# Order of the token-row evacuation and the last shared-expert rows on the scalar engine, and the semaphore waits of the combine matmuls, in the mixture phase

A Trainium2 kernel in raw Bass, reviewed for correctness before it was run.

## The reference

~~~python
import numpy as np
import jax
import jax.numpy as jnp
def _softmax(x, axis=-1):
    return jax.nn.softmax(x, axis=axis)
def _gelu(x):
    return jax.nn.gelu(x, approximate=True)
def _silu(x):
    return jax.nn.silu(x)
def _sigmoid(x):
    return jax.nn.sigmoid(x)
def _layernorm(x, axis=-1, eps=1e-05):
    m = jnp.mean(x, axis=axis, keepdims=True)
    v = jnp.var(x, axis=axis, keepdims=True)
    return (x - m) / jnp.sqrt(v + eps)
def _scatter_add(tgt, idx, src, axis=0):
    return tgt.at[idx].add(src)
def _segment_sum(src, seg, n):
    return jax.ops.segment_sum(src, seg, n)
kernel_name = 'mk_xattn_ffn_d1_seqx_r8_006601'
def setup_inputs(seed: int=0):
    np.random.seed(seed)
    _w = jnp.asarray
    def _rec_inputs():
        import jax
        import jax.numpy as jnp
        _rk = jax.random.key(seed)
        x = 7.22e-05 + 1 * jax.random.normal(jax.random.fold_in(_rk, 1), (16, 128, 256), jnp.float32)
        _lenS = 128 - jax.random.randint(jax.random.fold_in(_rk, 7), (16,), 0, max(1, 128 // 4) + 1, jnp.int32)
        _lenS2 = 128 - jax.random.randint(jax.random.fold_in(_rk, 8), (16,), 0, max(1, 128 // 4) + 1, jnp.int32)
        _ctx_1024P = jax.random.normal(jax.random.fold_in(_rk, 11), (16, 16, 128), jnp.float32)
        _ctx_1024c = jax.random.dirichlet(jax.random.fold_in(_rk, 511), 0.3 * jnp.ones((16,), jnp.float32), (16, 128))
        _ctx_1024t = jnp.einsum('bsk,bkd->bsd', _ctx_1024c, _ctx_1024P)
        _ctx_1024t = _ctx_1024t * jax.lax.rsqrt(jnp.mean(jnp.square(_ctx_1024t)) + 1e-12) * 0.953939
        ctx_1024 = -1.39393e-06 + 0.999914 * (_ctx_1024t + 0.3 * jax.random.normal(jax.random.fold_in(_rk, 611), (16, 128, 128), jnp.float32))
        fside_BxSx2_0 = jax.random.uniform(jax.random.fold_in(_rk, 12), (16, 128, 2), jnp.float32, 0.0, 0.999707)
        return (x, ctx_1024, fside_BxSx2_0)
    x, ctx_1024, fside_BxSx2_0 = _rec_inputs()
    def _L0_xattn_setup():
        import jax, jax.numpy as jnp
        import numpy as np
        DIM = 256
        CTX_DIM = 128
        N_HEADS = 32
        HEAD_DIM = DIM // N_HEADS
        POS_DIM = 2
        B, N, CTXN = (2, 256, 256)
        ROPE_BASE = 10000.0
        def apply_axial_rope(x, pos):
            b, n, h, d = x.shape
            p = pos.shape[-1]
            dpa = d // p
            half = dpa // 2
            freqs = ROPE_BASE ** (-jnp.arange(half, dtype=x.dtype) / half)
            ang = pos[..., :, None] * freqs
            cos = jnp.cos(ang)[:, :, None, :, :]
            sin = jnp.sin(ang)[:, :, None, :, :]
            xr = x.reshape(b, n, h, p, half, 2)
            x1, x2 = (xr[..., 0], xr[..., 1])
            out = jnp.stack([x1 * cos - x2 * sin, x1 * sin + x2 * cos], axis=-1)
            return out.reshape(b, n, h, d)
        key = jax.random.key(seed)
        ks = jax.random.split(key, 8)
        x = jax.random.normal(ks[0], (B, N, DIM), jnp.float32)
        ctx = jax.random.normal(ks[1], (B, CTXN, CTX_DIM), jnp.float32)
        pos_map = jax.random.uniform(ks[2], (B, N, POS_DIM), jnp.float32)
        ctx_pos_map = jax.random.uniform(ks[3], (B, CTXN, POS_DIM), jnp.float32)
        Wq = jax.random.normal(ks[4], (DIM, DIM), jnp.float32) / np.sqrt(DIM)
        Wkv = jax.random.normal(ks[5], (CTX_DIM, 2 * DIM), jnp.float32) / np.sqrt(CTX_DIM)
        Wout = jax.random.normal(ks[6], (DIM, DIM), jnp.float32) / np.sqrt(DIM)
        bout = jnp.zeros((DIM,), jnp.float32)
        return {'x': x, 'ctx': ctx, 'pos_map': pos_map, 'ctx_pos_map': ctx_pos_map, 'Wq': Wq, 'Wkv': Wkv, 'Wout': Wout, 'bout': bout}
    _L0_xattn_all = _L0_xattn_setup()
    _L0_xattn_in = {k: v for k, v in _L0_xattn_all.items() if k in ('Wq', 'Wkv', 'Wout', 'bout')}
    del _L0_xattn_all
    def _L0_ffn_setup():
        import jax, jax.numpy as jnp
        import numpy as np
        B, S, H = (1, 128, 256)
        I = 176
        E = 32
        K = 6
        G = 8
        TG = 3
        NSH = 2
        SCALE = 16.0
        C = 48
        def _moe_forward(x3, gate_w, w_gate_up, w_down, ws_gate_up, ws_down):
            b, s, h = x3.shape
            x = x3.reshape(-1, h)
            T = x.shape[0]
            logits = x @ gate_w.T
            grouped = logits.reshape(T, G, E // G)
            group_scores = jnp.max(grouped, axis=-1)
            _, group_idx = jax.lax.top_k(group_scores, TG)
            group_keep = jnp.zeros((T, G), bool).at[jnp.arange(T)[:, None], group_idx].set(True)
            masked = jnp.where(group_keep[..., None], grouped, 0.0)
            scores = masked.reshape(T, E)
            probs = jax.nn.softmax(scores.astype(jnp.float32), axis=-1)
            topk_w, topk_idx = jax.lax.top_k(probs, K)
            topk_w = topk_w * SCALE
            flat_e = topk_idx.reshape(-1)
            tok_idx = jnp.repeat(jnp.arange(T), K)
            oh = jax.nn.one_hot(flat_e, E, dtype=jnp.int32)
            pos = jnp.take_along_axis(jnp.cumsum(oh, axis=0) - 1, flat_e[:, None], axis=1)[:, 0]
            valid = pos < C
            slot = jnp.where(valid, flat_e * C + pos, E * C)
            buf = jnp.zeros((E * C + 1, h), x.dtype).at[slot].set(x[tok_idx])
            xb = buf[:E * C].reshape(E, C, h)
            gu = jnp.einsum('ech,ehf->ecf', xb, w_gate_up)
            g, u = jnp.split(gu, 2, axis=-1)
            act = jax.nn.silu(g) * u
            yb = jnp.einsum('eci,eih->ech', act, w_down)
            yflat = jnp.concatenate([yb.reshape(E * C, h), jnp.zeros((1, h), yb.dtype)], axis=0)
            y_pairs = yflat[slot].reshape(T, K, h)
            out = jnp.einsum('tk,tkh->th', topk_w.astype(x.dtype), y_pairs)
            gu_s = x @ ws_gate_up
            gs, us = jnp.split(gu_s, 2, axis=-1)
            out = out + jax.nn.silu(gs) * us @ ws_down
            return out.reshape(b, s, h)
        key = jax.random.key(seed)
        ks = jax.random.split(key, 6)
        s = 0.02
        return {'hidden_states': jax.random.normal(ks[0], (B, S, H), jnp.float32), 'gate_w': jax.random.normal(ks[1], (E, H), jnp.float32) * s, 'w_gate_up': jax.random.normal(ks[2], (E, H, 2 * I), jnp.float32) * s, 'w_down': jax.random.normal(ks[3], (E, I, H), jnp.float32) * s, 'ws_gate_up': jax.random.normal(ks[4], (H, 2 * I * NSH), jnp.float32) * s, 'ws_down': jax.random.normal(ks[5], (I * NSH, H), jnp.float32) * s}
    _L0_ffn_all = _L0_ffn_setup()
    _L0_ffn_in = {k: v for k, v in _L0_ffn_all.items() if k in ('gate_w', 'w_gate_up', 'w_down', 'ws_gate_up', 'ws_down')}
    del _L0_ffn_all
    return {'x': x, 'ctx_1024': ctx_1024, 'fside_BxSx2_0': fside_BxSx2_0, 'L0_xattn_Wq': _L0_xattn_in['Wq'], 'L0_xattn_Wkv': _L0_xattn_in['Wkv'], 'L0_xattn_Wout': _L0_xattn_in['Wout'], 'L0_xattn_bout': _L0_xattn_in['bout'], 'L0_ffn_gate_w': _L0_ffn_in['gate_w'], 'L0_ffn_w_gate_up': _L0_ffn_in['w_gate_up'], 'L0_ffn_w_down': _L0_ffn_in['w_down'], 'L0_ffn_ws_gate_up': _L0_ffn_in['ws_gate_up'], 'L0_ffn_ws_down': _L0_ffn_in['ws_down']}
def reference(x, ctx_1024, fside_BxSx2_0, L0_xattn_Wq, L0_xattn_Wkv, L0_xattn_Wout, L0_xattn_bout, L0_ffn_gate_w, L0_ffn_w_gate_up, L0_ffn_w_down, L0_ffn_ws_gate_up, L0_ffn_ws_down):
    import jax
    import jax.numpy as jnp
    def _L0_xattn_ref(x, ctx, pos_map, ctx_pos_map, Wq, Wkv, Wout, bout):
        import jax, jax.numpy as jnp
        import numpy as np
        DIM = 256
        CTX_DIM = 128
        N_HEADS = 32
        HEAD_DIM = DIM // N_HEADS
        POS_DIM = 2
        B, N, CTXN = (2, 256, 256)
        ROPE_BASE = 10000.0
        def apply_axial_rope(x, pos):
            b, n, h, d = x.shape
            p = pos.shape[-1]
            dpa = d // p
            half = dpa // 2
            freqs = ROPE_BASE ** (-jnp.arange(half, dtype=x.dtype) / half)
            ang = pos[..., :, None] * freqs
            cos = jnp.cos(ang)[:, :, None, :, :]
            sin = jnp.sin(ang)[:, :, None, :, :]
            xr = x.reshape(b, n, h, p, half, 2)
            x1, x2 = (xr[..., 0], xr[..., 1])
            out = jnp.stack([x1 * cos - x2 * sin, x1 * sin + x2 * cos], axis=-1)
            return out.reshape(b, n, h, d)
        b, n, _ = x.shape
        ctx_n = ctx.shape[1]
        q = (x @ Wq).reshape(b, n, N_HEADS, HEAD_DIM)
        k, v = jnp.split(ctx @ Wkv, 2, axis=-1)
        k = k.reshape(b, ctx_n, N_HEADS, HEAD_DIM)
        v = v.reshape(b, ctx_n, N_HEADS, HEAD_DIM)
        q = apply_axial_rope(q, pos_map)
        k = apply_axial_rope(k, ctx_pos_map)
        scale = 1.0 / np.sqrt(HEAD_DIM).astype(np.float32)
        logits = jnp.einsum('bqhd,bkhd->bhqk', q, k) * scale
        w = jax.nn.softmax(logits, axis=-1)
        attn = jnp.einsum('bhqk,bkhd->bqhd', w, v)
        attn = attn.reshape(b, n, N_HEADS * HEAD_DIM)
        return attn @ Wout + bout
    def _L0_ffn_ref(hidden_states, gate_w, w_gate_up, w_down, ws_gate_up, ws_down):
        import jax, jax.numpy as jnp
        import numpy as np
        B, S, H = (1, 128, 256)
        I = 176
        E = 32
        K = 6
        G = 8
        TG = 3
        NSH = 2
        SCALE = 16.0
        C = 48
        def _moe_forward(x3, gate_w, w_gate_up, w_down, ws_gate_up, ws_down):
            b, s, h = x3.shape
            x = x3.reshape(-1, h)
            T = x.shape[0]
            logits = x @ gate_w.T
            grouped = logits.reshape(T, G, E // G)
            group_scores = jnp.max(grouped, axis=-1)
            _, group_idx = jax.lax.top_k(group_scores, TG)
            group_keep = jnp.zeros((T, G), bool).at[jnp.arange(T)[:, None], group_idx].set(True)
            masked = jnp.where(group_keep[..., None], grouped, 0.0)
            scores = masked.reshape(T, E)
            probs = jax.nn.softmax(scores.astype(jnp.float32), axis=-1)
            topk_w, topk_idx = jax.lax.top_k(probs, K)
            topk_w = topk_w * SCALE
            flat_e = topk_idx.reshape(-1)
            tok_idx = jnp.repeat(jnp.arange(T), K)
            oh = jax.nn.one_hot(flat_e, E, dtype=jnp.int32)
            pos = jnp.take_along_axis(jnp.cumsum(oh, axis=0) - 1, flat_e[:, None], axis=1)[:, 0]
            valid = pos < C
            slot = jnp.where(valid, flat_e * C + pos, E * C)
            buf = jnp.zeros((E * C + 1, h), x.dtype).at[slot].set(x[tok_idx])
            xb = buf[:E * C].reshape(E, C, h)
            gu = jnp.einsum('ech,ehf->ecf', xb, w_gate_up)
            g, u = jnp.split(gu, 2, axis=-1)
            act = jax.nn.silu(g) * u
            yb = jnp.einsum('eci,eih->ech', act, w_down)
            yflat = jnp.concatenate([yb.reshape(E * C, h), jnp.zeros((1, h), yb.dtype)], axis=0)
            y_pairs = yflat[slot].reshape(T, K, h)
            out = jnp.einsum('tk,tkh->th', topk_w.astype(x.dtype), y_pairs)
            gu_s = x @ ws_gate_up
            gs, us = jnp.split(gu_s, 2, axis=-1)
            out = out + jax.nn.silu(gs) * us @ ws_down
            return out.reshape(b, s, h)
        return _moe_forward(hidden_states, gate_w, w_gate_up, w_down, ws_gate_up, ws_down)
    x = x + _L0_xattn_ref(_layernorm(x, axis=-1), ctx_1024, fside_BxSx2_0, fside_BxSx2_0, L0_xattn_Wq, L0_xattn_Wkv, L0_xattn_Wout, L0_xattn_bout)
    x = x + _L0_ffn_ref(_layernorm(x, axis=-1), L0_ffn_gate_w, L0_ffn_w_gate_up, L0_ffn_w_down, L0_ffn_ws_gate_up, L0_ffn_ws_down)
    return x
_drawn_inputs = setup_inputs
def setup_inputs(seed=0):
    import zlib
    import numpy as np
    out = dict(_drawn_inputs(seed))
    spreads = {'L0_xattn_bout': (0.0, 0.1)}
    factors = {'L0_ffn_gate_w': 3.912,
     'L0_ffn_w_gate_up': 2.972,
     'L0_ffn_w_down': 2.91,
     'L0_ffn_ws_gate_up': 3.235,
     'L0_ffn_ws_down': 3.263}
    for name, (base, spread) in spreads.items():
        noise = np.random.default_rng([zlib.crc32(name.encode()), seed]).standard_normal(out[name].shape)
        drawn = base * np.exp(spread * noise) if base else spread * noise
        out[name] = jnp.asarray(drawn.astype(out[name].dtype))
    for name, factor in factors.items():
        out[name] = (out[name] * factor).astype(out[name].dtype)
    return out
~~~

## The kernel before

This version deadlocked:

~~~text
DeadlockException: Deadlock detected!
simulate(): machine quiescent with 25 timeline(s) still parked — deadlock:
  core 0 I-3191: parked on SemWait { wait: SyncWait { sync_type: semaphore, id: 225, ant_name: Some("ro_ok"), wait_mode: sem_ge_imm, wait_value: Some(16), wait_reg: None }, receive_overhead_ns: 0 }
  core 0 I-3365: parked on SemWait { wait: SyncWait { sync_type: semaphore, id: 228, ant_name: Some("dn_ok"), wait_mode: sem_ge_imm, wait_value: Some(13), wait_reg: None }, receive_overhead_ns: 35 }
  core 0 I-3367: parked on DeviceAcquire { device: Engine { engine: Pool, component: WAIT_STAGE }, role: OTHER, parts: DeviceParts { mask: 65535, mode: 0 } }
  core 0 I-3369: parked on DeviceAcquire { device: Engine { engine: Pool, component: WAIT_STAGE }, role: OTHER, parts: DeviceParts { mask: 65535, mode: 0 } }
  core 0 I-3371: parked on DeviceAcquire { device: Engine { engine: Pool, component: WAIT_STAGE }, role: OTHER, parts: DeviceParts { mask: 65535, mode: 0 } }
  core 0 I-3374: parked on DeviceAcquire { device: Engine { engine: Pool, component: WAIT_STAGE }, role: OTHER, parts: DeviceParts { mask: 65535, mode: 0 } }
  core 0 I-3619: parked on SemWait { wait: SyncWait { sync_type: semaphore, id: 224, ant_name: Some("dn_mm"), wait_mode: sem_ge_imm, wait_value: Some(13), wait_reg: None }, receive_overhead_ns: 4 }
[cut]
~~~

Parts that the change does not touch are left out, as marked.

~~~python
from contextlib import ExitStack
import numpy as np
import concourse.bass as bass
from concourse import mybir
ALU = mybir.AluOpType
ACT = mybir.ActivationFunctionType
AX = mybir.AxisListType
F32 = mybir.dt.float32
F16 = mybir.dt.float16
U32 = mybir.dt.uint32
P = 128
NB, D, DC = 16, 256, 128
NH, HD = 32, 8
QUADS, SLOT = NH // 4, 32
DK = D // P
MAXROW = 3 * HD
HALF = SLOT // 2
SCALE = float(1.0 / np.sqrt(np.float32(HD)))
EPS = 1e-5
TWO_PI = 6.283185
BIG = 12582912.0
NE, INNER, TOPK, CAP = 32, 176, 6, 48
GROUPS, TOPG = 8, 3
SHARED = 2 * INNER
ROUTE_SCALE = 16.0
WUP = 64.0
RESIDENT = 10
IH = INNER // 2
T = NB * P
NPAIR, LANE = NE // 2, 64
GANG = 4
USED = LANE + CAP
FIND = 8
# ... lines 34 to 42 left out
def build(nc, x, ctx_in, pos, wq, wkv, wout, bout, gate_w, w_gu, w_dn, ws_gu, ws_dn, out):
    with ExitStack() as es:
        def keep(name, shape, dt=F32):
            return es.enter_context(nc.sbuf_tensor(name, shape, dt))
        def sem(name):
            return es.enter_context(nc.semaphore(name))
        X = keep("X", [P, NB, D])
# ... lines 50 to 88 left out
class Ahead:
# ... lines 90 to 113 left out
    PARTS = DK + 2
def attention(nc, sem, X, identf, st2, ring, ahead, x, ctx_in, pos, wq, wkv, wout, bout):
    with ExitStack() as es:
        def sb(name, shape, dt=F32):
            return es.enter_context(nc.sbuf_tensor(name, shape, dt))
        POS = sb("POS", [P, NB, 2])
        WQ = sb("WQ", [P, DK, D])
        WKV = sb("WKV", [P, 2 * D])
        WO = sb("WO", [P, DK, D])
        BO = sb("BO", [P, D])
        identh = sb("identh", [P, P], F16)
        CT = [sb(f"CT{i}", [P, DC]) for i in range(2)]
# ... lines 126 to 134 left out
        V = [sb(f"V{i}", [P, NH * SLOT + SLOT]) for i in range(2)]
# ... lines 136 to 139 left out
        OT = sb("OT", [P, 4, P])
# ... lines 141 to 150 left out
        RC = sb("RC", [P, NB, 4, 2])
        RS = sb("RS", [P, NB, 4, 2])
        bank = [es.enter_context(nc.psum_tensor(f"bank{i}", [P, 512], F32)) for i in range(8)]
# ... lines 154 to 553 left out
def mixture(nc, sem, X, identf, st2, ring, ahead, out):
    G4, R = 4, CAP // 4
    FC = [(0, 128), (128, 128), (256, SHARED - 256)]
    SPLIT = [(c, a, b) for c in range(DK) for a, b in ((0, 0), (0, 1), (1, 0))]
    AHEAD = 3
    HB = 6
    H_STORED = [16 * len(range(i, NB // 2, HB // 2)) for i in range(HB // 2)]
    ROW = D + NE
    SAME = [sum(GANG - i for i in range(j)) * P for j in range(GANG + 1)]
    YW = 5
    with ExitStack() as es:
        def sb(name, shape, dt=F32):
            return es.enter_context(nc.sbuf_tensor(name, shape, dt))
        table = nc.dram_tensor("table", (T, ROW), F32, kind="Internal").ap()
        gw, WSG, WSD, zero, gw_in, w2_in = ahead.gw, ahead.WSG, ahead.WSD, ahead.zero, ahead.gw_in, ahead.w2_in
        acc = nc.dram_tensor("acc", (T + GANG * P, D), F32, kind="Internal").ap()
# ... lines 570 to 625 left out
        bank = [es.enter_context(nc.psum_tensor(f"mbank{i}", [P, 512], F32)) for i in range(8)]
        GU, TB, LG = bank[0:4], bank[5:7], bank[7]
        DN = bank[4], bank[7]
        XB = bank[5], bank[0], bank[6], bank[1]
        EB, YB, ET = bank[0:2], bank[3:5], bank[5:7]
        ZB = bank[2], bank[7]
# ... lines 632 to 644 left out
        dn_ok, ro_in = sem("dn_ok"), sem("ro_in")
        eup_mm, es_ok, ea_ok, eaT_mm, eaT_ok, y_mm, ys_ok = (sem(n) for n in ("eup_mm", "es_ok", "ea_ok", "eaT_mm", "eaT_ok", "y_mm", "ys_ok"))
        sum_in, yw_ok = sem("sum_in"), sem("yw_ok")
        add_in = [sem(f"add_in{j}") for j in range(GANG)]
# ... lines 649 to 674 left out
            sp.wait_ge(wt_ok, 1)
            sp.dma_start(table[:, D:ROW].rearrange("(b p) e -> p b e", p=P), wt[:, :, :]).then_inc(wt_in, 16)
            for k in range(4):
                if k == 3:
                    sp.wait_ge(up_mm, 12)
                    ring.load(sp, RESIDENT)
                sp.wait_ge(ro_ok, 4 * k + 4)
                sp.dma_start(acc[512 * k:512 * k + 512, :].rearrange("(b p) d -> p b d", p=P), X[:, 4 * k:4 * k + 4, :]).then_inc(ro_in, 16)
            sp.wait_ge(ro_in, 16 * 4)
            ring.load(sp, RESIDENT + 1)
            for k in range(RESIDENT + 2, NPAIR):
                sp.wait_ge(y_mm, k - RESIDENT - 1)
                ring.load(sp, k)
            for j in range(GANG):
                sp.wait_ge(add_in[j], 16 * (NPAIR // GANG))
            for k in range(4):
                rows = slice(T // 4 * k, T // 4 * k + T // 4)
                sp.dma_start(out[rows, :].rearrange("(p r) d -> p (r d)", p=P), acc[rows, :].rearrange("(p r) d -> p (r d)", p=P)).then_inc(sum_in, 16)
            sp.wait_ge(zero_in, 32)
            sp.wait_ge(sum_in, 64)
        @block.gpsimd
        def _(pool):
            pool.memset(tri[:, :], 1.0).then_inc(mc_ok, 1)
            pool.memset(carry[:, :], 0.0).then_inc(mc2_ok, 1)
            pool.wait_ge(mc_ok, 1)
            pool.affine_select(out=tri[:, 0:P], in_=tri[:, 0:P], compare_op=ALU.is_ge, fill=0.0, base=0,
                               pattern=[[1, P]], channel_multiplier=-1).then_inc(mc2_ok, 1)
            pool.iota(io8[:, :], [[1, GROUPS]], base=0, channel_multiplier=0, allow_small_or_imprecise_dtypes=True).then_inc(mc2_ok, 1)
            pool.iota(io32[:, :], [[1, NE]], base=0, channel_multiplier=0, allow_small_or_imprecise_dtypes=True).then_inc(mc2_ok, 1)
            pool.iota(io64[:, :], [[0, 2], [1, LANE]], base=0, channel_multiplier=0, allow_small_or_imprecise_dtypes=True).then_inc(mc2_ok, 1)
            pool.memset(xbT[:, :, NE * CAP:], 0.0).then_inc(mc2_ok, 1)
            pool.memset(ones[:, :], 1.0).then_inc(mc2_ok, 1)
            pool.iota(spare[:, :], [[0, NPAIR // GANG], [P, GANG]], base=T, channel_multiplier=1, allow_small_or_imprecise_dtypes=True).then_inc(lanes_ok, 1)
            for w in range(2):
                pool.wait_ge(lanes_ok, 1 + 3 * w)
                a = LANE * w
                pool.memset(limit[a:a + LANE, :], 1.0 + w).then_inc(lanes_ok, 1)
                pool.memset(lift[a:a + LANE, :], T + 2.0).then_inc(lanes_ok, 1)
                pool.wait_ge(lanes_ok, 3 + 3 * w)
                pool.affine_select(out=lift[a:a + LANE, :], in_=lift[a:a + LANE, :], compare_op=ALU.is_ge, fill=0.0, base=-CAP,
                                   pattern=[[0, 1]], channel_multiplier=1).then_inc(lanes_ok, 1)
            pool.wait_ge(lanes_ok, 7)
            for g in range(G4):
                rows = slice(NE * g, NE * g + NE)
                pool.wait_ge(mc2_ok, 7 + 2 * g)
                at_least(pool, ranks_ok, 2 * g)
                pool.iota(thr[rows, :], [[1, R]], base=R * g, channel_multiplier=0, allow_small_or_imprecise_dtypes=True).then_inc(mc2_ok, 1)
                pool.iota(own[rows, :], [[1, NE]], base=0, channel_multiplier=-1, allow_small_or_imprecise_dtypes=True).then_inc(mc2_ok, 1)
                for to in (ranks[rows, :], cum[rows, T:]):
                    pool.iota(to, [[1, 2 * FIND]], base=R * g + 1, channel_multiplier=0, allow_small_or_imprecise_dtypes=True).then_inc(ranks_ok, 1)
            def gated(k, f):
                n = FC[f][1]
                pool.wait_ge(sg_ok, 3 * k + f + 1)
                pool.tensor_tensor(ac[k % 2][0:n, f, :], ac[k % 2][0:n, f, :], sg[(3 * k + f) % 2][0:n, :], ALU.mult).then_inc(ac_ok, 1)
            def residual(k, half=None):
                for m in tiles(k, half):
                    pool.wait_ge(dn_ok, m + 1)
                    pool.tensor_tensor(X[:, m, :], X[:, m, :], ro[m % 2][:, :], ALU.add).then_inc(ro_ok, 1)
            def gather(i):
                for r in range(3 * i, 3 * i + 3):
                    pool.wait_ge(toki_ok, 1 + r // FIND)
                    pool.indirect_dma_start(xg[:, r, :], None, table[:, :], bass.IndirectOffsetOnAxis(ap=toki[:, r:r + 1], axis=0)
                                            ).then_inc(xg_in[r], 16)
            pool.wait_ge(mc2_ok, 7 + 2 * G4)
            pool.wait_ge(ranks_ok, 2 * G4)
            for f in range(3):
                gated(0, f)
            gated(1, 0)
            residual(0)
            gated(1, 1)
            gated(1, 2)
            gated(2, 0)
            residual(1)
            for i in range(HB // 2):
                pool.wait_ge(h_in[i], H_STORED[i])
            pool.wait_ge(wt_in, 16)
            gather(0)
            gated(2, 1)
            gather(1)
            gated(2, 2)
            gather(2)
            gather(3)
            residual(2)
            residual(3)
            pool.wait_ge(zero_in, 32)
            pool.wait_ge(ro_in, 16 * 4)
            pool.wait_ge(dst_ok, 1)
            for k in range(NPAIR):
                j = k % GANG
                pool.wait_ge(ys_ok, k + 1)
                if j == 0 and k:
                    for i in range(GANG):
                        pool.wait_ge(add_in[i], 16 * (k // GANG))
                pool.indirect_dma_start(acc[:, :], bass.IndirectOffsetOnAxis(ap=dst[0:USED, k:k + 1], axis=0),
                                        ys[j][0:USED, :], None, compute_op=ALU.add).then_inc(add_in[j], 16)
        @block.scalar
        def _(act):
            act.wait_ge(mv2_ok, 2)
            act.activation(rs2[:, :], nb2[:, :], ACT.Sqrt).then_inc(std2, 1)
            act.wait_ge(gwT_mm, 1)
            act.activation(gwT[:, 0], TB[0][:, 0:DK * NE].rearrange("p (c e) -> p c e", c=DK), ACT.Copy, scale=WUP).then_inc(gwT_hi, 1)
            act.wait_ge(rs2_ok, 2)
            def norm(m):
                at_least(act, hT_mm, m - HB + 1)
                at_least(act, h_in[m % HB // 2], 16 * (m // HB))
                act.activation(h[:, m % HB, :], X[:, m, :], ACT.Identity, bias=nb2[:, m:m + 1],
                               scale=rs2[:, m:m + 1]).then_inc(h_ok, 1)
            def hi(m):
                act.wait_ge(hT_mm, m + 1)
                act.copy(hT[:, 0, :, m * P:m * P + P], TB[m % 2][:, 0:D].rearrange("p (c t) -> p c t", c=DK)).then_inc(hT_hi, 1)
            for m in range(NB + AHEAD):
                if m < NB:
                    norm(m)
                if m >= AHEAD:
                    hi(m - AHEAD)
            def gate(k, f):
                c, n = 3 * k + f, FC[f][1]
                act.wait_ge(up_mm, c + 1)
                if c > 1:
                    act.wait_ge(*product(c - 2))
                act.activation(sg[c % 2][0:n, :], GU[2 * (c % 2)][0:n, :], ACT.Silu, scale=1 / WUP)
                if c == 3:
                    for i in range(HB // 2):
                        act.wait_ge(h_in[i], H_STORED[i])
                at_least(act, dn_mm, 4 * (k - 1))
                act.activation(ac[k % 2][0:n, f, :], GU[2 * (c % 2) + 1][0:n, :], ACT.Copy, scale=1 / WUP).then_inc(sg_ok, 1)
            def shared_rows(k, half=None):
                for m in tiles(k, half):
                    act.wait_ge(dn_mm, m + 1)
                    at_least(act, ro_ok, m - 1)
                    act.copy(ro[m % 2][:, :], DN[m % 2][:, 0:D]).then_inc(dn_ok, 1)
            act.wait_ge(lg_mm, 4)
            gate(0, 0)
            gate(0, 1)
            act.wait_ge(sc_ok, 1)
            act.activation(ex[:, :, :], sc[:, :, :], ACT.Exp).then_inc(ex_ok, 1)
            gate(0, 2)
            gate(1, 0)
            shared_rows(0)
            gate(1, 1)
            gate(1, 2)
            gate(2, 0)
            shared_rows(1)
            gate(2, 1)
            gate(2, 2)
            gate(3, 0)
            gate(3, 1)
            shared_rows(2, 0)
            gate(3, 2)
            shared_rows(2, 1)
            shared_rows(3)
            for g in range(NPAIR // GANG):
                act.wait_ge(row_mm, g + 1)
                act.copy(tokrow[:, GANG * g:GANG * g + GANG, :], TB[g % 2][:, :].rearrange("p (k l) -> p k l", k=GANG)).then_inc(row_ok, 1)
            act.wait_ge(toki_ok, 2)
            for r in range(0, R, 2):
                place_rows(act, act.copy, r)
            def evac_eaT(k):
                act.wait_ge(eaT_mm, k + 1)
                at_least(act, y_mm, k - 1)
                act.copy(eaT[k % 2][:, :, :], ET[k % 2][0:IH, 0:2 * P].rearrange("p (m q) -> p m q", m=2)).then_inc(eaT_ok, 1)
            def evac_z(k):
                act.wait_ge(z_mm, k + 1)
                at_least(act, add_in[k % GANG], 16 * (k // GANG))
                act.copy(ys[k % GANG][:, :], ZB[k % 2][:, 0:D]).then_inc(ys_ok, 1)
            for k in range(NPAIR):
                act.wait_ge(eup_mm, k + 1)
                at_least(act, ea_ok, k - 1)
                act.activation(es_[k % 2][:, :, :], EB[k % 2][:, 0:INNER].rearrange("p (q m) -> p m q", m=2), ACT.Silu).then_inc(es_ok, 1)
                if k > 0:
                    evac_eaT(k - 1)
                if k > 2:
                    evac_z(k - 3)
            evac_eaT(NPAIR - 1)
            for k in range(NPAIR - 3, NPAIR):
                evac_z(k)
        @block.vector
        def _(dve):
            done = [0]
            def step(ins):
                done[0] += 1
                ins.then_inc(route, 1)
                dve.wait_ge(route, done[0])
            for m in range(NB):
                ins = dve.bn_aggr(mv2[:, m, :], st2[:, m, :])
            ins.then_inc(mv2_ok, 1)
            dve.wait_ge(mv2_ok, 1)
            dve.tensor_scalar(nb2[:, :], mv2[:, :, 1], EPS, None, ALU.add).then_inc(mv2_ok, 1)
            dve.wait_ge(std2, 1)
            dve.reciprocal(rs2[:, :], rs2[:, :]).then_inc(rs2_ok, 1)
            dve.wait_ge(rs2_ok, 1)
            dve.scalar_tensor_tensor(out=nb2[:, :], in0=mv2[:, :, 0], scalar=-1.0, in1=rs2[:, :],
                                     op0=ALU.mult, op1=ALU.mult).then_inc(rs2_ok, 1)
            dve.wait_ge(gwT_hi, 1)
            dve.scalar_tensor_tensor(out=gwT[:, 1], in0=TB[0][:, 0:DK * NE].rearrange("p (c e) -> p c e", c=DK), scalar=WUP,
                                     in1=gwT[:, 0], op0=ALU.mult, op1=ALU.subtract).then_inc(gwT_ok, 1)
            def evac_logits(k):
                dve.wait_ge(lgT_mm, k + 1)
                at_least(dve, lg_mm, k - 1)
                dve.tensor_scalar(sg[k % 2][0:NE, :], DN[0][0:NE, :], 1 / WUP, None, ALU.mult).then_inc(lgT_ok, 1)
            for m in range(NB):
                rows, part = TB[m % 2][:, 0:D].rearrange("p (c t) -> p c t", c=DK), slice(m * P, m * P + P)
                dve.wait_ge(hT_hi, m + 1)
                dve.tensor_tensor(hT[:, 1, :, part], rows, hT[:, 0, :, part], ALU.subtract).then_inc(hT_ok, 1)
                if m % 4 == 1 and m > 4:
                    evac_logits(m // 4 - 1)
            evac_logits(3)
            dve.wait_ge(lg_mm, 4)
            dve.wait_ge(mc2_ok, 7 + 2 * G4)
            lg = LG[:, :].rearrange("p (b g k) -> p b g k", b=NB, g=GROUPS)
            step(dve.tensor_reduce(gm[:, :, :], lg, axis=AX.X, op=ALU.max))
            for m in range(NB):
                ins = dve.max(gv[:, m, :], gm[:, m, :])
            step(ins)
            for m in range(NB):
                ins = dve.max_index(gi[:, m, :], gv[:, m, :], gm[:, m, :])
            step(ins)
            step(dve.tensor_copy(gif[:, :, :], gi[:, :, :]))
            for k in range(TOPG):
                ins = dve.tensor_tensor(kp[k][:, :, :], io8[:, :].unsqueeze(1).broadcast_to([P, NB, GROUPS]),
                                        gif[:, :, k].unsqueeze(2).broadcast_to([P, NB, GROUPS]), ALU.is_equal)
            step(ins)
            step(dve.tensor_tensor(kp[0][:, :, :], kp[0][:, :, :], kp[1][:, :, :], ALU.add))
            step(dve.tensor_tensor(kp[0][:, :, :], kp[0][:, :, :], kp[2][:, :, :], ALU.add))
            step(dve.tensor_tensor(sc[:, :, :].rearrange("p b (g k) -> p b g k", g=GROUPS), lg,
                                   kp[0][:, :, :].unsqueeze(3).broadcast_to([P, NB, GROUPS, NE // GROUPS]), ALU.mult))
            step(dve.tensor_reduce(smx[:, :], sc[:, :, :], axis=AX.X, op=ALU.max))
            dve.tensor_tensor(sc[:, :, :], sc[:, :, :], smx[:, :].unsqueeze(2).broadcast_to([P, NB, NE]), ALU.subtract).then_inc(sc_ok, 1)
            dve.wait_ge(ex_ok, 1)
            step(dve.tensor_reduce(ssum[:, :], ex[:, :, :], axis=AX.X, op=ALU.add))
            step(dve.reciprocal(smx[:, :], ssum[:, :]))
            dve.scalar_tensor_tensor(out=wt[:, :, :], in0=ex[:, :, :], scalar=ROUTE_SCALE,
                                     in1=smx[:, :].unsqueeze(2).broadcast_to([P, NB, NE]), op0=ALU.mult, op1=ALU.mult).then_inc(wt_ok, 1)
            for m in range(NB):
                ins = dve.max(gv[:, m, :], ex[:, m, :])
            step(ins)
            for m in range(NB):
                ins = dve.max_index(gi[:, m, :], gv[:, m, :], ex[:, m, :])
            step(ins)
            step(dve.tensor_copy(eih[:, :, :], gi[:, :, :]))
            def mask(k):
                to = chosen if k == 0 else eq[k % 3]
                done[0] += 1
                dve.tensor_tensor(to[:, :, :], io32[:, :].unsqueeze(1).broadcast_to([P, NB, NE]),
                                  eih[:, :, k].unsqueeze(2).broadcast_to([P, NB, NE]), ALU.is_equal).then_inc(route, 1)
            mask(0)
            mask(1)
            for k in range(1, TOPK):
                made = done[0]
                if k + 1 < TOPK:
                    mask(k + 1)
                dve.wait_ge(route, made)
                done[0] += 1
                dve.tensor_tensor(chosen[:, :, :], chosen[:, :, :], eq[k % 3][:, :, :], ALU.add).then_inc(route, 1)
            dve.wait_ge(route, done[0])
            for g in range(G4):
                ins = dve.tensor_copy(chosen4[:, :, g, :], chosen[:, :, :])
            ins.then_inc(chosen_ok, 1)
            step(dve.tensor_scalar(own[:, :], own[:, :], 0.0, None, ALU.is_equal))
            step(dve.tensor_tensor(place[:, :, :], io64[:, :].unsqueeze(1).broadcast_to([P, R, 2 * LANE]),
                                   thr[:, :].unsqueeze(2).broadcast_to([P, R, 2 * LANE]), ALU.is_equal))
            for c in range(4):
                dve.wait_ge(cum_mm, c + 1)
                if c < 3:
                    step(dve.tensor_tensor(carry[:, c + 1:c + 2], carry[:, c:c + 1], TB[c % 2][:, 511:512], ALU.add))
                dve.tensor_scalar(cum[:, 512 * c:512 * c + 512], TB[c % 2][:, :], carry[:, c:c + 1], None, ALU.add).then_inc(cum_ok, 1)
            dve.wait_ge(cum_ok, 4)
            dve.wait_ge(ranks_ok, 2 * G4)
            for half, (a, e) in enumerate(((0, FIND), (FIND, R))):
                dve.max_index(found[:, a:a + FIND], ranks[:, a:a + FIND], cum[:, :]).then_inc(found_ok, 1)
                dve.wait_ge(found_ok, half + 1)
                dve.tensor_scalar(toki[:, a:e], found[:, a:e], float(T - 1), None, ALU.min).then_inc(toki_ok, 1)
            step(dve.tensor_scalar(tok[:, :], found[:, 0:R], float(T), None, ALU.min))
            own_r = own[:, :].unsqueeze(1).broadcast_to([P, R, NE])
            dve.tensor_tensor(tw[:, :, 0, :], own_r, tok[:, :].unsqueeze(2).broadcast_to([P, R, NE]), ALU.mult).then_inc(tt_ok, 1)
            dve.wait_ge(lanes_ok, 7)
            dve.wait_ge(tt_mm, 1)
            for w in range(2):
                rows = slice(LANE * w, LANE * w + LANE)
                dve.tensor_scalar(tpair[rows, :], TB[0][rows, w:NE:2], lift[rows, :], None, ALU.add).then_inc(tp_ok, 1)
            dve.wait_ge(tp_ok, 2)
            dve.tensor_tensor(spread[:, :, :], identf[:, :].unsqueeze(1).broadcast_to([P, NPAIR, P]),
                              tpair[:, :].unsqueeze(2).broadcast_to([P, NPAIR, P]), ALU.mult).then_inc(spread_ok, 1)
            for f in range(3):
                n = FC[f][1]
                dve.wait_ge(sg_ok, 9 + f + 1)
                dve.tensor_tensor(ac[1][0:n, f, :], ac[1][0:n, f, :], sg[(9 + f) % 2][0:n, :], ALU.mult).then_inc(ac3_ok, 1)
            dve.wait_ge(row_ok, NPAIR // GANG)
            for k in range(NPAIR):
                later = tokrow[:, k:k + GANG - k % GANG, :].rearrange("p k l -> p (k l)")[:, LANE:]
                n = (GANG - k % GANG) * P - LANE
                dve.tensor_scalar(sg[0][:, 0:n], later, tpair[:, k:k + 1], None, ALU.is_equal, ALU.add,
                                  accum_out=again[:, k:k + 1]).then_inc(flag, 1)
                dve.wait_ge(flag, k + 1)
            dve.tensor_scalar(again[:, :], again[:, :], limit[:, :], None, ALU.is_ge).then_inc(flag, 1)
            dve.wait_ge(flag, NPAIR + 1)
            dve.scalar_tensor_tensor(out=again[:, :], in0=tpair[:, :], scalar=float(T), in1=again[:, :], op0=ALU.is_ge, op1=ALU.max).then_inc(flag, 1)
            dve.tensor_tensor(moved[:, :], spare[:, :], tpair[:, :], ALU.subtract).then_inc(flag, 1)
            dve.wait_ge(flag, NPAIR + 3)
            dve.tensor_tensor(moved[:, :], moved[:, :], again[:, :], ALU.mult).then_inc(flag, 1)
            dve.wait_ge(flag, NPAIR + 4)
            dve.tensor_tensor(dst[:, :], moved[:, :], tpair[:, :], ALU.add).then_inc(dst_ok, 1)
            for r in range(1, R, 2):
                place_rows(dve, dve.tensor_copy, r)
            for r in range(R):
# ... lines 980 to 999 left out
            for k in range(NPAIR):
                dve.wait_ge(es_ok, k + 1)
                at_least(dve, eaT_mm, k - 1)
                dve.tensor_tensor(ea[k % 2][:, :, :], EB[k % 2][:, INNER:2 * INNER].rearrange("p (q m) -> p m q", m=2),
                                  es_[k % 2][:, :, :], ALU.mult).then_inc(ea_ok, 1)
                if k == 0:
                    weights()
                matches(k)
                if k > 1:
                    weighted(k - 2)
            weighted(NPAIR - 2)
            weighted(NPAIR - 1)
        @block.tensor
        def _(pe):
            pe.wait_ge(gw_in, 16)
            for c in range(DK):
                ins = pe.transpose(TB[0][:, c * NE:c * NE + NE], gw[:, c * P:c * P + P], identf[0:NE, 0:NE])
            ins.then_inc(gwT_mm, 1)
            pe.wait_ge(gwT_ok, 1)
            def logits(k):
                pe.wait_ge(hT_ok, 4 * k + 4)
                at_least(pe, lgT_ok, k)
                for i, (c, a, b) in enumerate(SPLIT):
                    ins = pe.matmul(DN[0][0:NE, :], gwT[:, a, c, :], hT[:, b, c, 512 * k:512 * k + 512],
                                    start=(i == 0), stop=(i == len(SPLIT) - 1))
                ins.then_inc(lgT_mm, 1)
            def turn_logits(k):
                pe.wait_ge(lgT_ok, k + 1)
                for m in range(4 * k, 4 * k + 4):
                    ins = pe.transpose(LG[:, m * NE:m * NE + NE], sg[k % 2][0:NE, (m - 4 * k) * P:(m - 4 * k) * P + P], identf[0:NE, 0:NE])
                ins.then_inc(lg_mm, 1)
            for m in range(NB):
                pe.wait_ge(h_ok, m + 1)
                at_least(pe, hT_ok, m - 1)
                for c in range(DK):
                    ins = pe.transpose(TB[m % 2][:, c * P:c * P + P], h[:, m % HB, c * P:c * P + P], identf[:, :])
                ins.then_inc(hT_mm, 1)
                if m % 4 == 1 and m > 4:
                    logits(m // 4 - 1)
                if m % 4 == 3 and m > 4:
                    turn_logits(m // 4 - 1)
            logits(3)
            turn_logits(3)
            pe.wait_ge(ahead.wsg_lo, 1)
            pe.wait_ge(w2_in, 16 * 2)
            def up(k, f):
                i, (a, n) = 3 * k + f, FC[f]
                at_least(pe, sg_ok, i - 1)
                for w in range(2):
                    for j, (c, u, v) in enumerate(SPLIT):
                        ins = pe.matmul(GU[2 * (i % 2) + w][0:n, :], WSG[:, c, u, w * SHARED + a:w * SHARED + a + n],
                                        hT[:, v, c, 512 * k:512 * k + 512], start=(j == 0), stop=(j == len(SPLIT) - 1))
                ins.then_inc(up_mm, 1)
            def down(m):
                k, j = m // 4, m % 4
                pe.wait_ge(*product(3 * k + 2))
                at_least(pe, dn_ok, m - 1)
                if m == 1:
                    pe.wait_ge(sc_ok, 1)
                for f in range(3):
                    n = FC[f][1]
                    ins = pe.matmul(DN[m % 2][:, 0:D], ac[k % 2][0:n, f, j * P:j * P + P], WSD[0:n, f, :], start=(f == 0), stop=(f == 2))
                ins.then_inc(dn_mm, 1)
            def slot_tokens():
                pe.wait_ge(tt_ok, 1)
                for r in range(R):
                    ins = pe.matmul(TB[0][:, 0:NE], place[:, r, :], tw[:, r, 0, :], start=(r == 0), stop=(r == R - 1))
                ins.then_inc(tt_mm, 1)
            def token_rows():
                pe.wait_ge(spread_ok, 1)
                for g in range(NPAIR // GANG):
                    at_least(pe, row_ok, g - 1)
                    pe.matmul(TB[g % 2][:, :], ones[:, :], spread[:, GANG * g:GANG * g + GANG, :], start=True, stop=True).then_inc(row_mm, 1)
            def cumulate(c):
                at_least(pe, cum_ok, c - 1)
                for i in range(4):
                    ins = pe.matmul(TB[c % 2][:, i * P:512], chosen4[:, 4 * c + i, :, :], tri[:, 0:512 - i * P], start=(i == 0), stop=(i == 3))
                ins.then_inc(cum_mm, 1)
            for f in range(3):
                up(0, f)
            up(1, 0)
            for m in range(4):
                down(m)
            up(1, 1)
            up(1, 2)
            up(2, 0)
            pe.wait_ge(chosen_ok, 1)
            for c in range(4):
                cumulate(c)
            for m in range(4, 8):
                down(m)
            up(2, 1)
            up(2, 2)
            slot_tokens()
            up(3, 0)
            up(3, 1)
            for m in tiles(2, 0):
                down(m)
            up(3, 2)
            for m in tiles(2, 1):
                down(m)
            token_rows()
            for m in tiles(3):
                down(m)
            pe.wait_ge(sg_ok, 12)
            pe.wait_ge(row_ok, NPAIR // GANG)
            for r in range(R):
                pe.wait_ge(xg_in[r], 16)
                at_least(pe, xb_ok[r % 2], r // 2 - 1)
                for c in range(DK):
                    ins = pe.transpose(XB[r % 4][:, c * P:c * P + P], xg[:, r, c * P:c * P + P], identf[:, :])
                ins.then_inc(xb_mm, 1)
            def slot_weights():
                pe.wait_ge(tw_ok, 1)
                pe.wait_ge(dn_ok, NB)
                for r in range(R):
                    ins = pe.matmul(ZB[1][:, 0:NE], place[:, r, :], tw[:, r, 1, :], start=(r == 0), stop=(r == R - 1))
                ins.then_inc(tw_mm, 1)
            for w in range(2):
                pe.wait_ge(xb_ok[w], R // 2)
            def pair_up(k):
                place = k % len(ring.gu)
                ring.wait(pe, k)
                for c in range(DK):
                    for e in (2 * k, 2 * k + 1):
                        lane = slice(LANE * (e % 2), LANE * (e % 2) + LANE)
                        ins = pe.matmul(EB[k % 2][lane, 0:2 * INNER], xbT[:, c, e * CAP:e * CAP + LANE], ring.gu[place][:, e % 2, c, :],
                                        start=(c == 0), stop=(c == DK - 1), tile_position=(0, LANE * (e % 2)))
                ins.then_inc(eup_mm, 1)
            def pair_turn(k):
                pe.wait_ge(ea_ok, k + 1)
                at_least(pe, eaT_ok, k - 1)
                for m in range(2):
                    ins = pe.transpose(ET[k % 2][0:IH, m * P:m * P + P], ea[k % 2][:, m, :], identf[:, :])
                ins.then_inc(eaT_mm, 1)
            def pair_down(k):
                place = k % len(ring.gu)
                pe.wait_ge(eaT_ok, k + 1)
                at_least(pe, yw_ok, k - 1)
                for m in range(2):
                    for e in (2 * k, 2 * k + 1):
                        lane = slice(LANE * (e % 2), LANE * (e % 2) + LANE)
                        ins = pe.matmul(YB[k % 2][lane, 0:D], eaT[k % 2][:, m, lane], ring.dn[place][:, e % 2, m, :],
                                        start=(m == 0), stop=(m == 1), tile_position=(0, LANE * (e % 2)))
                ins.then_inc(y_mm, 1)
            def combine(k):
                g, j = k // GANG, k % GANG
                pe.wait_ge(yw_ok, k + 1)
                pe.wait_ge(same_ok, k + 1)
                at_least(pe, ys_ok, k - 1)
                if k == 1:
                    pe.wait_ge(es_ok, 1)
                for i in range(j + 1):
                    a = SAME[i] + (j - i) * P
                    for half in range(2):
                        ins = pe.matmul(ZB[k % 2][:, 0:D], same[g % 2][:, a:a + P], yw[(k - j + i) % YW][:, half, :],
                                        start=(i + half == 0), stop=(i == j and half == 1))
                ins.then_inc(z_mm, 1)
            for k in range(NPAIR):
                at_least(pe, ea_ok, k - 1)
                pair_up(k)
                if k == 0:
                    slot_weights()
                if k > 0:
                    pair_turn(k - 1)
                if k > 1:
                    pair_down(k - 2)
                if k > 2:
                    combine(k - 3)
            pair_turn(NPAIR - 1)
            pair_down(NPAIR - 2)
            combine(NPAIR - 3)
            pair_down(NPAIR - 1)
            combine(NPAIR - 2)
            combine(NPAIR - 1)
_INS = ["x", "ctx_1024", "fside_BxSx2_0", "L0_xattn_Wq", "L0_xattn_Wkv", "L0_xattn_Wout", "L0_xattn_bout",
        "L0_ffn_gate_w", "L0_ffn_w_gate_up", "L0_ffn_w_down", "L0_ffn_ws_gate_up", "L0_ffn_ws_down"]
def kernel(**inputs):
    import concourse.bacc as bacc
    from concourse.bass_utils import run_bass_kernel_spmd
    nc = bacc.Bacc("TRN2", target_bir_lowering=False, num_devices=1)
    arrays, args = {}, []
    for name in _INS:
        a = np.ascontiguousarray(inputs[name])
        arrays[f"in_{name}"] = a
        args.append(nc.dram_tensor(f"in_{name}", a.shape, F32, kind="ExternalInput").ap())
    out = nc.dram_tensor("out", (T + CAP, D), F32, kind="ExternalOutput").ap()
    build(nc, *args, out)
    r = run_bass_kernel_spmd(nc, [arrays], core_ids=[0])
    return r.results[0]["out"][:T].reshape(NB, P, D)
~~~

## The change

The change lets the scalar engine evacuate the four `tokrow` groups before the last four shared-expert row tiles. That is the order in which the tensor engine now produces them: `token_rows()` first, then `down(m)` for `tiles(3)`. It also drops a special wait on `es_ok` in `combine(1)`, because other waits on the tensor engine already cover what it ordered. The arithmetic stays the same.

~~~diff
--- before.py
+++ after.py
@@ -821,12 +821,12 @@
             gate(3, 1)
             shared_rows(2, 0)
             gate(3, 2)
             shared_rows(2, 1)
-            shared_rows(3)
             for g in range(NPAIR // GANG):
                 act.wait_ge(row_mm, g + 1)
                 act.copy(tokrow[:, GANG * g:GANG * g + GANG, :], TB[g % 2][:, :].rearrange("p (k l) -> p k l", k=GANG)).then_inc(row_ok, 1)
+            shared_rows(3)
             act.wait_ge(toki_ok, 2)
             for r in range(0, R, 2):
                 place_rows(act, act.copy, r)
             def evac_eaT(k):
@@ -1146,10 +1146,8 @@
                 g, j = k // GANG, k % GANG
                 pe.wait_ge(yw_ok, k + 1)
                 pe.wait_ge(same_ok, k + 1)
                 at_least(pe, ys_ok, k - 1)
-                if k == 1:
-                    pe.wait_ge(es_ok, 1)
                 for i in range(j + 1):
                     a = SAME[i] + (j - i) * P
                     for half in range(2):
                         ins = pe.matmul(ZB[k % 2][:, 0:D], same[g % 2][:, a:a + P], yw[(k - j + i) % YW][:, half, :],
~~~

## The check

The check is the build for the chip, then a run in the instruction-level simulator with its race detector on. The run must end, and the outputs must be finite and agree with the reference within bounds. The ways it can end:

A. it passes
B. a data race: two accesses to the same memory (SBUF, PSUM or DRAM) that nothing orders, a PSUM bank conflict among them
C. a semaphore race: a wait that different increments can meet, or an increment or clear that is not ordered with a wait and can change what the wait sees
D. deadlock or hang: instructions wait on each other for ever, whether the build finds the cycle, the simulator stops, or the run times out
E. NaN or inf turns up in an output or on the way
F. wrong values: finite, but they differ from the reference by more than the check allows
G. a read of memory that was never written or still holds another tile's data, or an access out of bounds
H. the build refuses the kernel: no space, an operand or instruction that the hardware rules do not allow, or a check of the builder such as low-precision accumulation
I. the chip stops the program with an error

## The review, before the run

**Old cycle.** PE runs `token_rows()` before `for m in tiles(3): down(m)`. Group g=2 needs `at_least(pe, row_ok, g - 1)`, so `row_ok` must reach 1. The old ACT order ran `shared_rows(3)` first, which waits for `dn_mm` 13. PE raises that only after `token_rows()`. The dump shows ACT parked on `dn_mm >= 13`, as this predicts.

**New order, step by step.**
- ACT `shared_rows(2, 1)` needs `dn_mm` 11 and 12 and `ro_ok` 9 and 10. PE issues `down(10)` and `down(11)` before `token_rows()`. Pool reaches `residual(2)` after gathers that need only `toki_ok` 2 and earlier stores.
- PE g=0 and g=1 need only `spread_ok`. DVE raises it after `tt_mm`, which PE gives before `up(3, 0)`.
- ACT copies group 0 and `row_ok` becomes 1, so g=2 goes. `row_ok` 2 releases g=3.
- `down(12)` needs `product(11)`, the third DVE product of `ac3_ok`. Those products need `sg_ok` 10 to 12, raised by gates that precede the `tokrow` copies on ACT. DVE issues them before `dve.wait_ge(row_ok, NPAIR // GANG)`.
- `shared_rows(3)` needs `dn_mm` 13 to 16 and `ro_ok` 11 to 14. Pool's `residual` follows `dn_ok` one tile at a time, so this drains.
- `gate(3, 2)` needs `ac3_ok` 1. DVE gets there without `row_ok`.
- SP's last `ro_ok` 16 then holds, and so does `ro_in` 64 for the Pool scatters.

**Banks 5 and 6 (`TB`).** DVE reads `TB[0]` into `tpair` before `spread_ok`. ACT's reads are fenced by `row_ok` for g=2 and g=3, and by `pe.wait_ge(row_ok, NPAIR // GANG)` before the `XB` transposes. PE's `down` writes use banks 4 and 7, so the overlap meets no bank collision of the kind the Trainium skill's PSUM page describes.

**Bank 7 after the removed wait.** `combine(1)` writes `ZB[1]`, the bank of `DN[1]`.
- ACT's last `DN[1]` read is m=15. `slot_weights()` holds PE with `pe.wait_ge(dn_ok, NB)`, and NB is 16.
- The `slot_weights` result should be read by DVE's `weights()`, which DVE issues before any `weighted`. `combine(1)` waits for `yw_ok` 2.
- The dropped condition is also implied. `combine(1)` runs in PE trip 4 after `pair_turn(3)`, which waits for `ea_ok` 4. DVE raises that only after `es_ok` 4.

**Other bank reuse.** Bank 2 (`ZB[0]`) and bank 3 (`YB[0]`) were last read by `gate(3, 2)`, covered by `sg_ok` 12. Bank 4 (`YB[1]`) is covered by `dn_ok` 16. Banks 0, 1, 5 and 6 are covered by the two `xb_ok` waits of `R // 2`, which is 6.

**Pair pipeline.** In trip k PE does `pair_up(k)`, `pair_turn(k-1)`, `pair_down(k-2)` and `combine(k-3)`. The `ea_ok`, `eaT_ok`, `yw_ok` and `ys_ok` counts each refer to work that ACT or DVE can finish from earlier trips or earlier PE steps. No cycle appears in the shown code.

**Semaphore counts.** `row_ok` still totals 4 and `dn_ok` 16, each incremented only by ACT. `add_in[j]` totals 64 over four scatters, matching SP's final wait.

**SBUF.** `ro[m % 2]` is fenced by `ro_ok` m-1. DVE's scratch use of `sg[0]` follows its own product reads and `row_ok` 4. `tokrow` is now written while `down(12..15)` still reads `ac[1]` and `WSD`. This is safe unless the hidden allocation aliases them.

**Numerics.** Values and formulas are unchanged. Token numbers stay small integers.

**Least trusted place.** The allocations and helpers in the omitted lines: where `tokrow` and `spread` live, and what `place_rows`, `weights` and `weighted` wait on. The simulator did not finish these later stages in the deadlocked version, so a second fault could still surface there.

Chances: A 0.81, B 0.06, C 0.01, D 0.05, E 0.01, F 0.03, G 0.01, H 0.01, I 0.01.

Forecast: A

## The result

The version failed with a data race.

~~~text
RaceCondition: Single-core race (core 0)
WRITE(sg0) without proper synchronization with prior op READ(sg0) which is DVE instruction #516, but this WRITE is only synchronized with DVE instructions through #515.
Prior Instruction I-4015 : DVE TensorTensor wait:S[sg_ok]>=11 out=[dt.float32@ac1_set+512:[[1536, 128], [1, 512]]] in=[dt.float32@ac1_set+512:[[1536, 128], [1, 512]], dt.float32@sg0_set:[[512, 128], [1, 512]]] op=AluOpType.mult  update:S[ac3_ok]++1
Current Instruction I-4019 : DVE TensorScalarPtr wait:S[row_ok]>=4 out=[dt.float32@sg0_set:[[512, 128], [1, 448]], dt.float32@again_set:[[16, 128], [1, 1]]] in=[dt.float16@cum_set+64:[[2064, 128], [1, 448]], dt.float32@tpair_set:[[16, 128], [1, 1]]] op0=AluOpType.is_equal reverse0=False op1=AluOpType.add reverse1=False apply_transpose=False is_tensor_scalar_addr=False is_scalar_tensor_tensor=False is_tensor_tensor_scan=False negate_second_output=False  update:S[flag]++1
~~~

## The repair

A later version passed the same check. Against the failing version:

~~~diff
--- before.py
+++ after.py
@@ -954,24 +954,26 @@
                 dve.tensor_scalar(tpair[rows, :], TB[0][rows, w:NE:2], lift[rows, :], None, ALU.add).then_inc(tp_ok, 1)
             dve.wait_ge(tp_ok, 2)
             dve.tensor_tensor(spread[:, :, :], identf[:, :].unsqueeze(1).broadcast_to([P, NPAIR, P]),
                               tpair[:, :].unsqueeze(2).broadcast_to([P, NPAIR, P]), ALU.mult).then_inc(spread_ok, 1)
             for f in range(3):
                 n = FC[f][1]
                 dve.wait_ge(sg_ok, 9 + f + 1)
                 dve.tensor_tensor(ac[1][0:n, f, :], ac[1][0:n, f, :], sg[(9 + f) % 2][0:n, :], ALU.mult).then_inc(ac3_ok, 1)
             dve.wait_ge(row_ok, NPAIR // GANG)
+            dve.wait_ge(ac3_ok, 3)
             for k in range(NPAIR):
                 later = tokrow[:, k:k + GANG - k % GANG, :].rearrange("p k l -> p (k l)")[:, LANE:]
                 n = (GANG - k % GANG) * P - LANE
-                dve.tensor_scalar(sg[0][:, 0:n], later, tpair[:, k:k + 1], None, ALU.is_equal, ALU.add,
+                at_least(dve, flag, k - 1)
+                dve.tensor_scalar(sg[k % 2][:, 0:n // 2].bitcast(F16), later, tpair[:, k:k + 1], None, ALU.is_equal, ALU.add,
                                   accum_out=again[:, k:k + 1]).then_inc(flag, 1)
-                dve.wait_ge(flag, k + 1)
+            dve.wait_ge(flag, NPAIR)
             dve.tensor_scalar(again[:, :], again[:, :], limit[:, :], None, ALU.is_ge).then_inc(flag, 1)
             dve.wait_ge(flag, NPAIR + 1)
             dve.scalar_tensor_tensor(out=again[:, :], in0=tpair[:, :], scalar=float(T), in1=again[:, :], op0=ALU.is_ge, op1=ALU.max).then_inc(flag, 1)
             dve.tensor_tensor(moved[:, :], spare[:, :], tpair[:, :], ALU.subtract).then_inc(flag, 1)
             dve.wait_ge(flag, NPAIR + 3)
             dve.tensor_tensor(moved[:, :], moved[:, :], again[:, :], ALU.mult).then_inc(flag, 1)
             dve.wait_ge(flag, NPAIR + 4)
             dve.tensor_tensor(dst[:, :], moved[:, :], tpair[:, :], ALU.add).then_inc(dst_ok, 1)
             for r in range(1, R, 2):
~~~

## Which parts matter

Each of these was run through the same check:

- only the part of the repair at lines 963 to 963 (from `for k in range(NPAIR):`) of the failing version: passed the check
- only the part of the repair at lines 966 to 968 (from `dve.tensor_scalar(sg[0][:, 0:n], later, tpair[:, k:k + 1], None, ALU.i`) of the failing version: failed with a data race, as before

## Why

**The conflicting pair.** Both accesses are on the vector engine. The earlier one is one of the three products of token chunk 3 (counted from 0) in

`dve.tensor_tensor(ac[1][0:n, f, :], ac[1][0:n, f, :], sg[(9 + f) % 2][0:n, :], ALU.mult).then_inc(ac3_ok, 1)`

The tool prints it with `wait:S[sg_ok]>=11`. The code waits for `9 + f + 1`, so this is f=1, and (9 + 1) % 2 = 0 means it reads `sg[0]`. The f=0 and f=2 products read `sg[1]`.

The later one is the first trip of the `again` loop, which writes `sg[0][:, 0:n]` as scratch. The tool shows 448 columns, which is (4 - 0) * 128 - 64, together with the `row_ok >= 4` wait that stands before the loop.

**What ordered them.** Between the products and the loop stands only `dve.wait_ge(row_ok, NPAIR // GANG)`. Nothing there waits for the products to finish. Issue order on the engine is not accepted as completion, so the order has to come through what `row_ok` implies.

In the old scalar-engine order, `shared_rows(3)` stood before the `tokrow` copies. It waits for `dn_mm` 13 to 16. `down(12)` raises 13 only after `product(11)`, which by its use is `ac3_ok` 3. `row_ok` 4 would therefore have implied all three products. That same placement deadlocked: `token_rows()` stands before `down(12)` on the tensor engine, and its g=2 needs `row_ok` 1.

The change moves the copies ahead of `shared_rows(3)`. This breaks the cycle and also removes the only path from `ac3_ok` 3 to `row_ok`. What remains is `gate(3, 2)`, which waits on `product(9)`, that is `ac3_ok` 1, the f=0 product. This matches the report: the write is synchronized through #515, while the conflicting read is #516, the next product. The body of `product` is left out, so the mapping to `ac3_ok` is read from its uses.

**The repair.** `dve.wait_ge(ac3_ok, 3)` before the loop, run alone, passed. It is a cure: only these three products raise `ac3_ok` in the code shown, so the value 3 means the f=1 read is complete. It adds no cycle, since the products wait only on `sg_ok` 10 to 12, raised by gates ahead of the copies. A wait for 2 would cover `sg[0]` in the failing version (not run).

The other part changes the scratch to `sg[k % 2]` viewed as fp16, replaces the wait on every trip by `at_least(dve, flag, k - 1)`, and adds a wait for `NPAIR` after the loop. Run alone, it failed with a data race, as before. It does nothing for this fault; with it, trips also write `sg[1]`, which f=2 reads, so there the value 3 is needed.

The removed `es_ok` wait in `combine(1)` is not involved: the passing version does not restore it.

## On a chip

Harm on a chip looks unlikely, though nothing shown settles it. The Trainium skill calls the vector engine's queue in-order on its page about DVE state across instructions, and here a whole f=2 product and a `row_ok` wait lie between the read and the overwrite. The measurements of unsynchronized consecutive instructions on its VectorE page cover a read after a write, not a write after a read.

## The review in hindsight

The step that went wrong is "DVE's scratch use of `sg[0]` follows its own product reads and `row_ok` 4." It took program order on one engine as enough and did not ask which semaphore proves the product finished.

The review already held the pieces. It wrote that `down(12)` needs the third product of `ac3_ok`, that `gate(3, 2)` needs `ac3_ok` 1, and it listed `shared_rows(3)` after the copies in the new order. Put together, `row_ok` 4 guarantees only `ac3_ok` 1, while (9 + 1) % 2 = 0 makes the second product the reader of `sg[0]`. All of those lines were in view.

The review checked the move for new cycles and for PSUM bank reuse, but it never listed which orderings the old place of `shared_rows(3)` had supplied to waiters on `row_ok`. It named the omitted lines as the least trusted place, whereas the fault lay in printed code. Its account of the old cycle and of the removed `es_ok` wait stands.

## What to carry to other kernels

When a block is moved to break a deadlock, list every wait it contained and every semaphore raised after it. Each consumer of those semaphores may have relied on the wait that moved away. For a buffer reused as scratch on the same engine, find the semaphore value that proves the earlier reader completed. Program order on that engine did not satisfy the race detector here, and one direct wait on the reader's own semaphore did.
